# Transformer layer: relative-position attention followed by expert-choice mixture of experts

A Trainium2 kernel in raw Bass, and a series of changes to it. Each change is traced through the code, then its result is given.

The kernel runs five phases: `project`, `attend`, `output`, `choose` and `experts`. They hand most data on through DRAM tensors such as d_stack, d_v and d_ctx. In `attend` the engines work head by head at different leads: relative-position tables are made LEAD = 5 heads ahead, copied by the scalar engine into `skew_in`, written by SP to a ring of d_skew slots and read back skewed into `bias` NEXT = 3 heads ahead. The pool and vector engines mask and complete those blocks, and the tensor and vector engines add them to the scores before the softmax. Counting semaphores order the work across engines: `after` is a wait, and `settled` is the same wait followed, inside a loop, by one increment of `passed`.

## The inputs

The reference program's inputs, by name, type and shape:

~~~text
x: float32 [32, 512, 256, 4]
L0_tok_weight: float32 [256, 4]
L0_tok_weighted_sum: float32 [256, 256]
L0_attn_Wq: float32 [256, 256]
L0_attn_bq: float32 [256]
L0_attn_Wk: float32 [256, 256]
L0_attn_bk: float32 [256]
L0_attn_Wv: float32 [256, 256]
L0_attn_bv: float32 [256]
L0_attn_Wo: float32 [256, 256]
L0_attn_bo: float32 [256]
L0_attn_Wpk: float32 [256, 256]
L0_attn_bpk: float32 [256]
L0_attn_Wpq: float32 [256, 256]
L0_attn_bpq: float32 [256]
L0_attn_rel_emb: float32 [128, 256]
L0_attn_ln_g: float32 [256]
L0_attn_ln_b: float32 [256]
L0_ffn_router_w: float32 [256, 8]
L0_ffn_router_b: float32 [8]
L0_ffn_w1: float32 [8, 256, 1024]
L0_ffn_b1: float32 [8, 1024]
L0_ffn_w2: float32 [8, 1024, 256]
L0_ffn_b2: float32 [8, 256]
~~~

## The kernel

This version passes the check below. Parts that the changes do not touch are left out, as marked.

~~~python
from contextlib import ExitStack
import numpy as np
import concourse.bass as bass
from concourse import mybir
F32 = mybir.dt.float32
BF16 = mybir.dt.bfloat16
I32 = mybir.dt.int32
U32 = mybir.dt.uint32
ALU = mybir.AluOpType
ACT = mybir.ActivationFunctionType
AX = mybir.AxisListType
P = 128
S = 512
H = 256
ND = 4
NH = 16
HD = H // NH
QT = S // P
HC = H // P
SPAN = 64
NP = 2 * SPAN
DFF = 1024
NE = 8
TOPK = 512
FC = DFF // P
CT = TOPK // P
EPS = 1e-5
SCALE = float(1.0 / np.sqrt(np.float32(HD * 3)))
TLOW = P
TW = 2 * TLOW
ROW = QT * TW + P
PITCH = 2 * ROW
AHEAD = 4
SLOTS = 6
SIDE_A = (0, 0, 1, 0, 2, 1)
SIDE_B = (0, 1, 0, 2, 0, 1)
ST = SLOTS * HD
PLAIN = 3
KW = S + S // 2
SW = S + KW
RING = 8
LEAD = 5
NEXT = 3
SCORED = 4
SH = 2
SR = 4
GH = 4
NG = NH // GH
NS = NH // SH
VROW = HD + 1
CROW = 32
XG = H + NE
BITS = 30
def after(eng, sem, count):
    if not isinstance(count, int) or count > 0:
        eng.wait_ge(sem, count)
def settled(eng, sem, count, passed):
    after(eng, sem, count)
    if not isinstance(count, int):
        eng.sem_inc(passed, 1)
# ... lines 61 to 65 left out
    if steps > 1:
        body(steps - 1, True)
def build(nc, io, B):
    T = B * S
    NT = T // P
    with ExitStack() as top:
        def sem(name):
            return top.enter_context(nc.semaphore(name))
        def dram(name, shape, dt=F32):
            return nc.dram_tensor(name, shape, dt).ap()
        passed = sem("passed")
        d_tab = dram("d_tab", (2, 3, H, TW), BF16)
        d_stack = dram("d_stack", (B, SLOTS, H, SW), BF16)
        d_plain = dram("d_plain", (PLAIN, NH, TW), BF16)
        d_kterm = dram("d_kterm", (B, 3, NH, KW), BF16)
        d_v = dram("d_v", (B, S, NH * VROW))
        d_h = dram("d_h", (B, S, H))
        d_skew = dram("d_skew", (RING, P, PITCH))
        d_ctx = dram("d_ctx", (B, NG, P, S))
        d_share = dram("d_share", (B, NH, S))
        d_xg = dram("d_xg", (T, XG))
        d_scores = dram("d_scores", (P, NE, NT))
        d_floor = dram("d_floor", (P, 2))
        with ExitStack() as ctx:
            project(nc, io, B, ctx, sem, passed, d_tab, d_plain, d_stack, d_kterm, d_v, d_h)
        with ExitStack() as ctx:
            attend(nc, io, B, ctx, sem, passed, d_tab, d_plain, d_stack, d_kterm, d_v, d_skew, d_ctx)
        with ExitStack() as ctx:
            scores = ctx.enter_context(nc.sbuf_tensor("scores", [P, NE, NT], F32))
            with ExitStack() as inner:
                output(nc, io, B, inner, sem, passed, scores, d_h, d_ctx, d_share, d_xg)
            chosen = ctx.enter_context(nc.sbuf_tensor("chosen", [P, NE, CT], U32))
            w1, w2, b2 = (ctx.enter_context(nc.sbuf_tensor(name, shape, F32)) for name, shape in (
# ... lines 99 to 108 left out
def project(nc, io, B, ctx, sem, passed, d_tab, d_plain, d_stack, d_kterm, d_v, d_h):
    def sb(name, shape, dt=F32):
        return ctx.enter_context(nc.sbuf_tensor("p_" + name, shape, dt))
    def ps(name, shape):
        return ctx.enter_context(nc.psum_tensor("p_ps_" + name, shape, F32))
# ... lines 114 to 124 left out
    with ExitStack() as tctx:
        def tsb(name, shape, dt=F32):
            return tctx.enter_context(nc.sbuf_tensor("t_" + name, shape, dt))
        def tps(name, shape):
            return tctx.enter_context(nc.psum_tensor("t_ps_" + name, shape, F32))
# ... lines 130 to 152 left out
        t_in, t_const, t_dve, t_pe, t_pool, t_out = (
            sem("t_" + n) for n in ("in", "const", "dve", "pe", "pool", "out"))
        loads = [
            (ws, io["wsT"].rearrange("(c p) o -> p c o", p=P)),
# ... lines 157 to 170 left out
        with nc.Block() as block:
            @block.sync
            def _(sp):
                for dst, src in loads:
                    sp.dma_start(dst[:], src).then_inc(t_in, 16)
                for u in range(2):
                    sp.dma_start(xt[:, u], xT[u].rearrange("d (c p) s -> p (d c) s", p=P)).then_inc(x_in[u], 16)
                sp.wait_ge(t_dve, 26)
                for w in range(2):
                    for c in range(HC):
                        sp.dma_start(d_tab[w, :, c * P:(c + 1) * P, :].rearrange("t p x -> p t x"),
                                     parts[:, w, c]).then_inc(t_out, 16)
                sp.dma_start(d_plain.rearrange("t h x -> h t x"), plain_parts[:]).then_inc(t_out, 16)
                sp.wait_ge(t_out, 16 * (2 * HC + 1))
            @block.gpsimd
            def _(pool):
                nc.gpsimd.memset(minus_half[:], -0.5).then_inc(t_const, 1)
                pool.wait_ge(t_const, 1)
                pool.wait_ge(t_dve, 3)
                nc.gpsimd.tensor_tensor(rstd[:, 1:2], rstd[:, 0:1], minus_half[:, 0:1],
                                        ALU.pow).then_inc(t_pool, 1)
# ... lines 192 to 246 left out
            def _(pe):
                pe.wait_ge(t_dve, 6)
                for c in range(HC):
                    mm = pe.transpose(t_turn[:, c * P:(c + 1) * P], rel[:, c * P:(c + 1) * P], ident[:])
                mm.then_inc(t_pe, 1)
                pe.wait_ge(t_dve, 7)
                for w in range(2):
                    for c in range(HC):
                        mm = pe.matmul(t_pos[:, w], relT[:, c], wp[:, w, c], start=(c == 0),
                                       stop=(c == HC - 1))
                mm.then_inc(t_pe, 1)
                pe.wait_ge(t_dve, 8)
                for w in range(2):
                    for c in range(HC):
                        of = pos[:, w, c * P:(c + 1) * P]
                        pe.matmul(t_end[:, w, c], of, ends[:], start=True, stop=True)
                        mm = pe.matmul(t_tab[:, w * HC + c, 0:TW], of, pick[:, w], start=True, stop=True)
                mm.then_inc(t_pe, 1)
                pe.wait_ge(t_dve, 19)
                for c in range(HC):
                    pe.matmul(t_low[0:NH, 0:TW], own_low[:, c], tab_q[:, c], start=(c == 0), stop=(c == HC - 1))
                for c in range(HC):
                    mm = pe.matmul(t_low[:, TW:TW + 1], kterm_w[:, c], consts[:, 0, c, 0:1], start=(c == 0),
                                   stop=(c == HC - 1))
                mm.then_inc(t_pe, 1)
# ... lines 272 to 279 left out
    rest_q, rest_k = sb("rest_q", [P, HC, S]), sb("rest_k", [P, HC, KW])
    part_q = sb("part_q", [P, 2, 3, HC, S], BF16)
    part_k = sb("part_k", [P, 2, 3, HC, KW], BF16)
    full_t = sb("full_t", [2 * NH, S])
    part_t = sb("part_t", [2 * NH, 3, S], BF16)
# ... lines 285 to 287 left out
    m_qk = ps("m_qk", [P, 2, S])
    m_v = ps("m_v", [P, 2, H])
    m_t = ps("m_t", [2 * NH, S])
    (h_done, h_kept, st_done, mo_done, ve_done, rs_done, xn_done, turn_done, turnA, turnD,
     qk_done, qk_kept, t_done, t_kept, low_done, mid_done, parts_done, v_done, v_kept,
     v_const) = (sem("p_" + n) for n in (
         "h_done", "h_kept", "st_done", "mo_done", "ve_done", "rs_done", "xn_done", "turn_done",
         "turnA", "turnD", "qk_done", "qk_kept", "t_done", "t_kept", "low_done", "mid_done",
         "parts_done", "v_done", "v_kept", "v_const"))
    h_out = [sem(f"p_h_out{u}") for u in range(2)]
    v_out, t_out = sem("p_v_out"), sem("p_t_out")
    parts_out = [sem(f"p_parts_out{u}") for u in range(2)]
    DMAS = 2 * SLOTS
    CH = 2 * HC
    pairs = B // 2
    with nc.Block() as block:
        @block.sync
        def _(sp):
            def body(i, last):
                for u in range(2):
                    n = 2 * i + u
                    if not last:
                        settled(sp, h_done, 2 * (n + 1), passed)
                        sp.dma_start(xt[:, u], xT[n + 2].rearrange("d (c p) s -> p (d c) s", p=P)
                                     ).then_inc(x_in[u], 16)
                    settled(sp, h_kept, 2 * (n + 1), passed)
                    sp.dma_start(d_h[n].rearrange("(t p) o -> p t o", p=P), h_sb[:, u]).then_inc(h_out[u], 16)
                    settled(sp, v_kept, 2 * (n + 1), passed)
                    sp.dma_start(d_v[n].rearrange("(t p) o -> p t o", p=P),
                                 v_sb[:].rearrange("p t h r -> p t (h r)")).then_inc(v_out, 16)
                    settled(sp, parts_done, (CH + 1) * (n + 1), passed)
                    for j in range(SLOTS):
                        to = d_stack[n, j].rearrange("(c p) x -> p c x", p=P)
                        sp.dma_start(to[:, :, 0:S], part_q[:, u, SIDE_A[j]]).then_inc(parts_out[u], 16)
                        sp.dma_start(to[:, :, S:SW], part_k[:, u, SIDE_B[j]]).then_inc(parts_out[u], 16)
                    to = d_kterm[n].rearrange("t h x -> h t x")
                    sp.dma_start(to[:, :, 0:S], part_t[0:NH]).then_inc(t_out, 16)
                    sp.dma_start(to[:, :, S:], part_t[NH:, :, 0:KW - S]).then_inc(t_out, 16)
            peeled(sp, pairs, body)
            sp.wait_ge(v_out, 16 * B)
            sp.wait_ge(t_out, 32 * B)
            for u in range(2):
                sp.wait_ge(parts_out[u], 16 * DMAS * pairs)
                sp.wait_ge(h_out[u], 16 * pairs)
        @block.tensor
        def _(pe):
            def mixing(n, i, u, t):
# ... lines 335 to 390 left out
            def body(i, last):
                batch(2 * i, i, 0, True)
                batch(2 * i + 1, i, 1, not last)
            peeled(pe, pairs, body)
        @block.scalar
        def _(act):
# ... lines 397 to 403 left out
            def keep_turned(n):
                after(act, turn_done, HC * n + 1)
                nc.scalar.activation(xnT[:, 0], m_turn[:, 0], ACT.Identity).then_inc(turnA, 1)
            def keep_qk(n, i, u, m):
                c = m % HC
                if m == 0:
                    after(act, parts_out[u], 16 * DMAS * i)
                if m == HC:
                    after(act, t_done, n)
# ... lines 413 to 415 left out
                if m < HC:
                    nc.scalar.activation(full_q[:, c], src, ACT.Identity, bias=qk_bias[:, 0, c:c + 1])
                    ins = nc.scalar.activation(part_q[:, u, 0, c], src, ACT.Identity,
                                               bias=qk_bias[:, 0, c:c + 1])
                else:
                    for out in (full_k[:, c], part_k[:, u, 0, c]):
                        nc.scalar.activation(out[:, 0:S], src, ACT.Identity, bias=qk_bias[:, 2, c:c + 1])
                        ins = nc.scalar.activation(out[:, S:], src[:, 0:KW - S], ACT.Identity,
# ... lines 424 to 444 left out
            def body(i, last):
                batch(2 * i, i, 0, True)
                batch(2 * i + 1, i, 1, not last)
            peeled(act, pairs, body)
        @block.gpsimd
        def _(pool):
            nc.gpsimd.memset(v_sb[:, :, :, HD:HD + 1], 1.0).then_inc(v_const, 1)
            def power(n):
                after(pool, ve_done, n + 1)
                nc.gpsimd.tensor_tensor(rstd[:], var_eps[:], minus_half[:], ALU.pow).then_inc(rs_done, 1)
            def lower(n, u, m):
                c = m % HC
                after(pool, qk_kept, CH * n + m + 1)
                after(pool, parts_done, (CH + 1) * (n - 1) + m + 1 if not isinstance(n, int) or n else 0)
                left, full, part = ((rest_q[:, c], full_q[:, c], part_q[:, u, 0, c]) if m < HC else
                                    (rest_k[:, c], full_k[:, c], part_k[:, u, 0, c]))
                nc.gpsimd.tensor_tensor(left, full, part, ALU.subtract).then_inc(low_done, 1)
            def batch(n, u, more):
                for m in range(CH):
                    lower(n, u, m)
                if more:
                    power(n + 1)
                after(pool, t_kept, n + 1)
                nc.gpsimd.tensor_tensor(full_t[:], full_t[:], part_t[:, 0], ALU.subtract).then_inc(low_done, 1)
            power(0)
            def body(i, last):
                batch(2 * i, 0, True)
                batch(2 * i + 1, 1, not last)
            peeled(pool, pairs, body)
        @block.vector
        def _(dve):
# ... lines 476 to 479 left out
            def spread_of(n):
                settled(dve, st_done, QT * (n + 1), passed)
                for t in range(QT):
                    nc.vector.bn_aggr(moments[:, t], stats[:, t]).then_inc(mo_done, 1)
# ... lines 484 to 495 left out
            def keep_v(n, half):
# ... lines 497 to 499 left out
                nc.vector.tensor_tensor(
                    v_sb[:, 2 * half:2 * half + 2, :, 0:HD],
                    m_v[:].rearrange("p t (h d) -> p t h d", d=HD),
                    bv_row[:].rearrange("p (h d) -> p h d", d=HD).unsqueeze(1).to_broadcast([P, 2, NH, HD]),
                    ALU.add).then_inc(v_kept, 1)
            def split(n, u, m):
                c = m % HC
                after(dve, low_done, (CH + 1) * n + m + 1)
                if m < HC:
                    a, mid, low = rest_q[:, c], part_q[:, u, 1, c], part_q[:, u, 2, c]
                elif m < CH:
                    a, mid, low = rest_k[:, c], part_k[:, u, 1, c], part_k[:, u, 2, c]
                else:
                    a, mid, low = full_t[:], part_t[:, 1], part_t[:, 2]
# ... lines 514 to 541 left out
def attend(nc, io, B, ctx, sem, passed, d_tab, d_plain, d_stack, d_kterm, d_v, d_skew, d_ctx):
    def sb(name, shape, dt=F32):
        return ctx.enter_context(nc.sbuf_tensor("a_" + name, shape, dt))
    def ps(name, shape, dt=F32):
        return ctx.enter_context(nc.psum_tensor("a_ps_" + name, shape, dt))
    SLOT, ORIGIN, RAW, BACK = 28, 2 + 7, (0, 12), 2 + AHEAD * 28
    RIGHT, LEFT, OTHER, HOLES = (1, 11, 9), (-7, -1, 5), -5, (-6, 20)
    ident = sb("ident", [P, P])
    past = sb("past", [P, 2, P], I32)
    tabs = sb("tabs", [ST + 3 + PLAIN, 2, NH, TW], BF16)
    stack = sb("stack", [ST + 3 + PLAIN, SR, SH, SW], BF16)
    skew_in = sb("skew_in", [P, 2, 2, QT, TW])
    bias = sb("bias", [P, BACK + 2, P])
    high = sb("high", [P, AHEAD, 2, QT - 1])
    scored = sb("scored", [P, SCORED, QT, S])
    top_of = sb("top_of", [P, 2, QT])
    probsT = sb("probsT", [P, GH, QT, S])
    values = sb("values", [P, 2, QT, NH // 2, VROW])
    ctx_sb = sb("ctx_sb", [P, 2, S])
    m_tab = ps("m_tab", [P, 2, 2, TW])
    m_s = ps("m_s", [P, 2, S])
    m_t = ps("m_t", [P, 2, S])
    m_ctx = ps("m_ctx", [P, S])
    m_past = ps("m_past", [P, 2, P], I32)
    const_in, past_in, zeroed, zeroed_p, past_kept = (
        sem("a_" + n) for n in ("const_in", "past_in", "zeroed", "zeroed_p", "past_kept"))
    stack_in = [sem(f"a_stack_in{u}") for u in range(SR)]
    values_in = [sem(f"a_values_in{u}") for u in range(2)]
    skew_out = [sem(f"a_skew_out{u}") for u in range(2)]
    bias_in = [sem(f"a_bias_in{u}") for u in range(AHEAD)]
    (tab_done, tab_kept, high_kept, parted, filled, s_done, s_kept, lowered, turn_done, turned,
     pv_done, ctx_kept, ctx_out) = (sem("a_" + n) for n in (
         "tab_done", "tab_kept", "high_kept", "parted", "filled", "s_done", "s_kept", "lowered",
         "turn_done", "turned", "pv_done", "ctx_kept", "ctx_out"))
    STACKS = SLOTS + 1
    HEADS = B * NH
    PARTS = 5
    TURN = 2
    KEPT = TURN + 2 * GH - 1
    scratch = d_skew.tensor
    flat = bias[:]
    def blocks(first, *dims):
        return bass.AP(flat.tensor, flat.offset + first * P, [list(flat.ap[0]), *([a * P, c] for a, c in dims), [1, P]])
    def origin(hh):
        return ORIGIN + hh % AHEAD * SLOT
    def turned_at(g, j, k):
        a, c = (k, j) if g % 2 else (j, k)
        return probsT[:, a, c]
    def early(b, hh, lag):
        return isinstance(b, int) and b == 0 and hh < lag
    with nc.Block() as block:
        @block.sync
        def _(sp):
            sp.dma_start(ident[:], io["ident"]).then_inc(const_in, 16)
            sp.dma_start(past[:], io["past"]).then_inc(past_in, 16)
            for w in range(2):
                for j in range(SLOTS):
                    part = (SIDE_B if w == 0 else SIDE_A)[j]
                    sp.dma_start(tabs[j * HD:(j + 1) * HD, w],
                                 d_tab[w, part].rearrange("(h d) x -> d h x", d=HD)).then_inc(const_in, 16)
            sp.wait_ge(zeroed_p, 2)
            sp.dma_start(tabs[ST + 3:, 1], d_plain).then_inc(const_in, 16)
            def load_stack(b, g):
                u = g % SR
                for j in range(SLOTS):
                    sp.dma_start(stack[j * HD:(j + 1) * HD, u],
                                 d_stack[b, j, g * SH * HD:(g + 1) * SH * HD].rearrange("(h d) x -> d h x", d=HD)
                                 ).then_inc(stack_in[u], 16)
                sp.dma_start(stack[ST:ST + 3, u, :, S:], d_kterm[b, :, g * SH:(g + 1) * SH]
                             ).then_inc(stack_in[u], 16)
            def load_values(b, half):
                sp.dma_start(values[:, half],
                             d_v[b].rearrange("(t p) x -> p t x", p=P)[
                                 :, :, half * NH // 2 * VROW:(half + 1) * NH // 2 * VROW]
                             .rearrange("p t (h r) -> p t h r", r=VROW)).then_inc(values_in[half], 16)
            def write_tables(n, hh, par):
                u, slot = par % 2, par % RING
                settled(sp, tab_kept, 4 * (n + 1), passed)
                sp.dma_start(bass.AP(scratch, slot * P * PITCH, [[PITCH + 1, P], [ROW, 2], [1, QT * TW]]),
                             skew_in[:, u].rearrange("p w t x -> p w (t x)")).then_inc(skew_out[u], 16)
            def read_tables(n, b, hh):
                u, v, slot = hh % 2, hh % AHEAD, hh % RING
                settled(sp, skew_out[u], 16 * (NH // 2 * b + hh // 2 + 1), passed)
                settled(sp, s_kept, QT * (n - AHEAD + 1), passed)
                raw = bass.AP(flat.tensor, flat.offset + origin(hh) * P,
                              [list(flat.ap[0]), [(RAW[1] - RAW[0]) * P, 2], [1, 7 * P]])
                sp.dma_start(raw, bass.AP(scratch, slot * P * PITCH + P, [[PITCH, P], [ROW, 2], [1, 7 * P]])
                             ).then_inc(bias_in[v], 16)
            def store_ctx(b, g):
                settled(sp, ctx_kept, NG * b + g + 1, passed)
                to = d_ctx[b, g] if g >= 0 else d_ctx[b - 1, NG + g]
                sp.dma_start(to, ctx_sb[:, g % 2]).then_inc(ctx_out, 16)
            sp.wait_ge(zeroed_p, 4)
            for g in range(SR - 1):
                load_stack(0, g)
            load_values(0, 0)
# ... lines 638 to 642 left out
            def body(b, last):
                for hh in range(NH):
                    n = NH * b + hh
                    if not (last and hh + NEXT >= NH):
                        m = hh + NEXT
                        read_tables(n + NEXT, b + m // NH, m % NH)
                    if hh % SH == 0:
                        g = hh // SH + SR - 1
                        if not (last and g >= NS):
                            settled(sp, s_done, QT * n, passed)
                            load_stack(b + g // NS, g % NS)
                    if not (last and hh + LEAD >= NH):
                        write_tables(n + LEAD, (hh + LEAD) % NH, hh + LEAD)
                    if hh == TURN + GH and not early(b, hh, NH):
                        settled(sp, pv_done, n - hh, passed)
                        load_values(b, 1)
                    if hh == NH // 2 + TURN + GH and not last:
                        settled(sp, pv_done, n - TURN - GH, passed)
                        load_values(b + 1, 0)
                    if hh % GH == (KEPT + 1) % GH and not early(b, hh, KEPT):
# ... lines 663 to 665 left out
                store_ctx(B - 1, g)
            sp.wait_ge(ctx_out, 16 * NG * B)
        @block.gpsimd
        def _(pool):
            for at in (0, BACK):
                nc.gpsimd.memset(bias[:, at:at + 2], 0.0).then_inc(zeroed, 1)
            for v in range(AHEAD):
                for at in HOLES:
                    nc.gpsimd.memset(bias[:, origin(v) + at], 0.0).then_inc(zeroed, 1)
            def keep_high(n, par):
                u, v = par % 2, par % AHEAD
                after(pool, filled, 2 * (n - AHEAD + 1))
                settled(pool, tab_kept, 4 * (n + 1), passed)
                ends = skew_in[:, u, 0, 1:QT, 0:1]
                step = QT * TW + TW - 1 - TW
                nc.gpsimd.tensor_copy(high[:, v], bass.AP(ends.tensor, ends.offset, [
                    list(ends.ap[0]), [step, 2], [TW, QT - 1]])).then_inc(high_kept, 1)
            def part(n, b, hh):
                v = hh % AHEAD
                settled(pool, bias_in[v], 16 * (NH // AHEAD * b + hh // AHEAD + 1), passed)
                r = origin(hh)
                for out, of, right, count in (
                        ((RIGHT[1], 1), 3, True, 1), ((RIGHT[2], 1), 5, True, 1), ((LEFT[0], LEFT[1] - LEFT[0]), 1, False, 2),
                        ((OTHER, 1), RAW[1] + 1, False, 3), ((RIGHT[0], 1), 1, True, 1)):
                    if out[0] == RIGHT[0]:
                        settled(pool, parted, PARTS * (n + 1) - 1, passed)
                    sign = 1 if right else -1
                    nc.gpsimd.affine_select(
                        blocks(r + out[0], (out[1], count)), blocks(r + of, (2, count)),
                        pattern=[[0, count], [-sign, P]], base=0, channel_multiplier=sign,
                        compare_op=ALU.is_gt if right else ALU.is_ge, fill=none).then_inc(parted, 1)
            none = pool.to_reg(0.0)
            for m in range(LEAD):
                keep_high(m, m)
                if m >= LEAD - NEXT:
                    part(m - LEAD + NEXT, 0, m - LEAD + NEXT)
            def body(b, last):
                for hh in range(NH):
                    n = NH * b + hh
                    if not (last and hh + NEXT >= NH):
                        part(n + NEXT, b + (hh + NEXT) // NH, (hh + NEXT) % NH)
                    if not (last and hh + LEAD >= NH):
                        keep_high(n + LEAD, hh + LEAD)
            peeled(pool, B, body)
        @block.tensor
        def _(pe):
            def tables(n, b, hh, part):
                g, w, half = hh // SH, part % 2, part // 2
                if hh % SH == 0 and part == 0:
                    after(pe, stack_in[g % SR], 16 * STACKS * (NS // SR * b + g // SR + 1))
                after(pe, tab_kept, 4 * n + part - 1)
                for k in range(2):
                    at = (S if w else 0) + (2 * half + k) * P
                    rows = ST + 3 + PLAIN if w else ST
                    mm = pe.matmul(m_tab[:, w, k], stack[0:rows, g % SR, hh % SH, at:at + P], tabs[0:rows, w, hh],
                                   start=True, stop=True)
                mm.then_inc(tab_done, 1)
            def scores(n, hh, t):
# ... lines 724 to 726 left out
                bank = m_s[:, t % 2]
                row = stack[0:ST + 3, hh // SH % SR, hh % SH]
                q = row[:, t * P:(t + 1) * P]
                far = max(0, t - 1) * P
# ... lines 731 to 748 left out
                mm.then_inc(turn_done, 1)
            def context(n, b, g, k):
                half = g // (NG // 2)
                if k == 0:
                    if g % (NG // 2) == 0:
                        after(pe, values_in[half], 16 * (b + 1))
                    after(pe, ctx_kept, NG * b + g)
                after(pe, turned, QT * (n + GH - 1) + k + 1)
                for j in range(GH):
                    mm = pe.matmul(m_ctx[j * CROW:j * CROW + VROW], values[:, half, k, (g * GH + j) % (NH // 2)],
                                   turned_at(g, j, k), start=(k == 0), stop=(k == QT - 1), skip_group_check=True)
                mm.then_inc(pv_done, 1)
            pe.wait_ge(const_in, 16 * (2 + 2 * SLOTS))
            pe.wait_ge(zeroed_p, 4)
            for m in range(LEAD):
                for part in range(4):
                    tables(m, 0, m, part)
            def body(b, last):
                for hh in range(NH):
                    n, m = NH * b + hh, hh + LEAD
                    for t in range(QT):
                        scores(n, hh, t)
                        if t == 0 and not early(b, hh, TURN + GH):
                            k, at = (hh - TURN) % GH, hh - TURN - (hh - TURN) % GH - GH
                            context(n - TURN - k - GH, b - 1 if at < 0 else b, at % NH // GH, k)
# ... lines 774 to 786 left out
        def _(act):
            def keep_tables(n, par, part):
# ... lines 789 to 793 left out
                nc.scalar.activation(skew_in[:, u, w, 2 * half:2 * half + 2], m_tab[:, w], ACT.Identity
                                     ).then_inc(tab_kept, 1)
            def exponent(n, hh, k):
                after(act, turn_done, QT * n + k + 1)
# ... lines 798 to 818 left out
            peeled(act, B, body)
            for lag in range(TURN, 0, -1):
                for k in range(QT):
                    exponent(HEADS - lag, NH - lag, k)
            for g in (NG - 2, NG - 1):
                keep_context(B - 1, g)
        @block.vector
        def _(dve):
            nc.vector.memset(tabs[ST:, 1], 0.0).then_inc(zeroed_p, 1)
            nc.vector.memset(m_ctx[:], 0.0).then_inc(zeroed_p, 1)
            nc.vector.memset(stack[ST:, 0, :, 0:2 * S], 1.0).then_inc(zeroed_p, 1)
            nc.vector.memset(stack[ST:, 1:, :, 0:2 * S], 1.0).then_inc(zeroed_p, 1)
            dve.wait_ge(past_in, 16)
            nc.vector.tensor_copy(m_past[:], past[:]).then_inc(past_kept, 1)
            dve.wait_ge(zeroed, 2 + AHEAD * len(HOLES))
            dve.wait_ge(past_kept, 1)
            def fill(n, hh):
                v, r = hh % AHEAD, origin(hh)
                after(dve, high_kept, n + 1)
                settled(dve, parted, PARTS * (n + 1), passed)
                for w, (at, step) in enumerate(((LEFT[0], LEFT[1] - LEFT[0]), (RAW[1] + 1, 2))):
                    nc.vector.copy_predicated(
                        blocks(r + at, (step, QT - 1)), m_past[:, w].unsqueeze(1).to_broadcast([P, QT - 1, P]),
                        high[:, v, w].unsqueeze(2).to_broadcast([P, QT - 1, P])).then_inc(filled, 1)
            def add_bias(n, hh, t):
                r = origin(hh)
                if t == 0:
                    after(dve, filled, 2 * (n + 1))
                    after(dve, turn_done, QT * (n - SCORED + 1))
                settled(dve, s_done, QT * n + t + 1, passed)
                extra = (blocks(r, (BACK - r, 2), (1, 2)), blocks(r + LEFT[0], (9, QT)), blocks(r + HOLES[0], (5, QT)),
                         blocks(0, (r + LEFT[2], 2), (1, 2)))[t]
# ... lines 851 to 855 left out
            def lower(n, hh, t):
                at = scored[:, hh % SCORED, t]
                settled(dve, s_kept, QT * n + t + 1, passed)
                nc.vector.tensor_scalar(at, at, top_of[:, hh % 2, t:t + 1], None, ALU.subtract).then_inc(lowered, 1)
            fill(0, 0)
# ... lines 861 to 871 left out
def wait_tables(eng, skew_out, n, hh):
    if not (isinstance(n, int) and n < 2):
        eng.wait_ge(skew_out[hh % 2], 8 * (n - hh % 2))
def output(nc, io, B, ctx, sem, passed, scores, d_h, d_ctx, d_share, d_xg):
    def sb(name, shape, dt=F32):
        return ctx.enter_context(nc.sbuf_tensor("o_" + name, shape, dt))
    def ps(name, shape):
        return ctx.enter_context(nc.psum_tensor("o_ps_" + name, shape, F32))
# ... lines 880 to 894 left out
    sums = sb("sums", [rows, each, S])
    const_in, half_set = sem("o_const_in"), sem("o_half_set")
    sums_in, inverted = sem("o_sums_in"), sem("o_inverted")
    sums_out = [sem(f"o_sums_out{u}") for u in range(2)]
# ... lines 899 to 909 left out
    LOADS = 1 + 2 * HC
    SOFT = 6
    pairs = B // 2
    with nc.Block() as block:
        @block.sync
        def _(sp):
            first = d_ctx[0, 0, HD]
            for e in range(each):
                sp.dma_start(sums[:, e], bass.AP(first.tensor, first.offset + e * rows * CROW * S,
                                                 [[CROW * S, rows], [1, S]])).then_inc(sums_in, 16)
            for dst, src in consts:
                sp.dma_start(dst, src).then_inc(const_in, 16)
            def load_inputs(n, u):
                sp.dma_start(h_in[:, u], d_h[n].rearrange("(t p) o -> p t o", p=P)).then_inc(batch_in[u], 16)
                for c in range(HC):
                    at = d_ctx[n, c * (NG // HC)]
                    sp.dma_start(c_in[:, u, c], bass.AP(at.tensor, at.offset,
                                                        [[CROW * S, NH // HC], [S, HD], [1, S]])
                                 ).then_inc(batch_in[u], 16)
            def load_shares(n, u):
                for c in range(HC):
                    of = d_share[n, c * (NH // HC)]
                    sp.dma_start(shares[:, u, c], bass.AP(of.tensor, of.offset, [[S, NH // HC], [0, HD], [1, S]])
                                 ).then_inc(batch_in[u], 16)
            for u in range(2):
# ... lines 935 to 945 left out
            def store_xg(n, u):
                settled(sp, xg_done, n + 1, passed)
                sp.dma_start(d_xg.rearrange("(b t p) o -> b p t o", t=QT, p=P)[n], xg[:, u]
                             ).then_inc(xg_stored[u], 16)
            def body(i, last):
                for u in range(2):
                    n = 2 * i + u
                    settled(sp, h_done, n + 1, passed)
                    if not last:
                        load_inputs(n + 2, u)
# ... lines 956 to 965 left out
        @block.gpsimd
        def _(pool):
            nc.gpsimd.memset(minus_half[:], -0.5).then_inc(half_set, 1)
            pool.wait_ge(half_set, 1)
            pool.wait_ge(const_in, 16 * len(consts))
            def scale_context(n, i, u):
                after(pool, batch_in[u], 16 * LOADS * (i + 1))
                after(pool, o_done, n - 1)
                nc.gpsimd.tensor_tensor(ctxn[:, u], c_in[:, u], shares[:, u], ALU.mult).then_inc(scaled, 1)
            def add_bias(n, u):
                nc.gpsimd.tensor_tensor(h_in[:, u], h_in[:, u], bo_row[:].unsqueeze(1).to_broadcast([P, QT, H]),
                                        ALU.add).then_inc(h_added, 1)
            def power(n):
                after(pool, ve_done, n + 1)
                nc.gpsimd.tensor_tensor(rstd[:], var_eps[:], minus_half[:], ALU.pow).then_inc(rs_done, 1)
            for u in range(2):
                scale_context(u, 0, u)
                add_bias(u, u)
            power(0)
            def body(i, last):
                for u in range(2):
                    n = 2 * i + u
                    if not last:
                        scale_context(n + 2, i + 1, u)
                    if not (last and u == 1):
                        power(n + 1)
                    if not last:
                        add_bias(n + 2, u)
            peeled(pool, pairs, body)
        @block.tensor
        def _(pe):
# ... lines 997 to 1012 left out
            def route(n):
# ... lines 1014 to 1019 left out
                mm.then_inc(r_done, 1)
            pe.wait_ge(const_in, 16 * len(consts))
            for u in range(2):
                project_out(u, u)
# ... lines 1024 to 1032 left out
        def _(act):
            def body(i, last):
                for u in range(2):
                    n = 2 * i + u
                    for c in range(HC):
                        after(act, turn_done, HC * n + c + 1)
                        after(act, r_done, n)
                        nc.scalar.activation(xT[:, c], m_turn[:, c], ACT.Identity).then_inc(turned, 1)
                    after(act, soft, SOFT * n + 3)
                    nc.scalar.activation(expd[:], logits[:], ACT.Exp).then_inc(exp_done, 1)
            peeled(act, pairs, body)
        @block.vector
        def _(dve):
            dve.wait_ge(sums_in, 16 * each)
            for e in range(each):
                nc.vector.reciprocal(sums[:, e], sums[:, e]).then_inc(inverted, 1)
            dve.wait_ge(const_in, 16 * len(consts))
            def moments_of(n, i, u):
                after(dve, o_done, n + 1)
# ... lines 1052 to 1096 left out
def choose(nc, io, NT, ctx, sem, passed, scores, chosen, d_scores, d_floor, load_expert):
    def sb(name, shape, dt=F32):
        return ctx.enter_context(nc.sbuf_tensor("c_" + name, shape, dt))
    def ps(name, shape):
        return ctx.enter_context(nc.psum_tensor("c_ps_" + name, shape, F32))
    ET = NE * NT
# ... lines 1103 to 1106 left out
    CH = P // NE
# ... lines 1108 to 1118 left out
    LOW = 32
    HIGH = TOPK // LOW
# ... lines 1121 to 1129 left out
    GB = min(ET, S)
# ... lines 1131 to 1135 left out
    ROUND = 5
    START = 4
    with nc.Block() as block:
        @block.sync
        def _(sp):
            sp.dma_start(d_scores, scores[:]).then_inc(scores_out, 16)
            for dst, src in ((before_f, io["before"]), (iota, io["iota"]), (place, io["place"]),
                             (group, io["group"])):
                sp.dma_start(dst[:], src).then_inc(c_in, 16)
            sp.wait_ge(scores_out, 16)
            for e in range(NE):
                sp.dma_start(spread[e * CH:(e + 1) * CH],
                             d_scores.rearrange("(c r) e t -> e c r t", c=CH)[e]).then_inc(spread_in, 16)
            for e in range(2):
                load_expert(sp, e, e)
            sp.wait_ge(c_dve, START + ROUND * BITS + 2)
            sp.dma_start(d_floor, pair[:]).then_inc(floor_out, 16)
            sp.wait_ge(floor_out, 16)
            sp.dma_start(floors[:], d_floor.partition_broadcast(P)).then_inc(floors_in, 16)
        @block.tensor
        def _(pe):
            pe.wait_ge(c_dve, START)
            with pe.Fori(0, BITS, 1) as r:
                after(pe, c_dve, START + ROUND * r + 2)
                pe.matmul(m_count[:], group[:], held[:], start=True, stop=True).then_inc(c_pe, 1)
            base = START + ROUND * BITS
            pe.wait_ge(c_dve, base + 1)
            pe.matmul(m_count[:], group[:], held[:], start=True, stop=True).then_inc(c_pe, 1)
            for stage, ready in ((0, base + 4), (1, base + 11)):
                pe.wait_ge(c_dve, ready)
                flat = mask[:].rearrange("p e t -> p (e t)")
                for g in range(ET // GB):
                    pe.matmul(m_below[:, g], before[:], flat[:, g * GB:(g + 1) * GB], start=True, stop=True)
                    mm = pe.matmul(m_all[:, g], ones[:], flat[:, g * GB:(g + 1) * GB], start=True, stop=True)
                mm.then_inc(c_pe, 1)
            for e in range(NE):
                pe.wait_ge(c_hot, 4 * (e + 1))
                for t in range(NT):
                    mm = pe.matmul(m_list[:, e], hot_low[:, e % 2, :, t], what[:, e % 2, :, :, t],
                                   start=(t == 0), stop=(t == NT - 1), skip_group_check=True)
                mm.then_inc(c_listed, 1)
# ... lines 1177 to 1259 left out
def experts(nc, io, T, ctx, sem, passed, chosen, d_xg, w1, w2, b2, w_in, load_expert):
    def sb(name, shape, dt=F32):
        return ctx.enter_context(nc.sbuf_tensor("e_" + name, shape, dt))
    def ps(name, shape):
        return ctx.enter_context(nc.psum_tensor("e_ps_" + name, shape, F32))
# ... lines 1265 to 1277 left out
    W = 3
    with nc.Block() as block:
        @block.sync
        def _(sp):
            sp.dma_start(ident[:], io["ident"]).then_inc(const_in, 16)
            sp.dma_start(b1[:], io["b1T"]).then_inc(const_in, 16)
            def body(i, last):
                for u in range(2):
                    if not last:
                        settled(sp, ready, CT * (2 * i + u + 1), passed)
                        load_expert(sp, 2 * i + u + 2, u)
            peeled(sp, NE // 2, body)
        @block.gpsimd
        def _(pool):
            def gather(e, i, u):
                settled(pool, picked, e + 1, passed)
                for c in range(CT):
                    nc.gpsimd.indirect_dma_start(
                        out=rows[:, u, c], out_offset=None, in_=d_xg,
                        in_offset=bass.IndirectOffsetOnAxis(ap=index[:, u, c:c + 1], axis=0)
                    ).then_inc(rows_in[u], 16)
            def add_to_out(e, u):
                for c in range(CT):
                    settled(pool, ready, CT * e + c + 1, passed)
                    nc.gpsimd.indirect_dma_start(
                        out=out_rows, out_offset=bass.IndirectOffsetOnAxis(ap=index[:, u, c:c + 1], axis=0),
                        in_=result[:, u, c], in_offset=None, compute_op=ALU.add).then_inc(added, 16)
                settled(pool, added, 16 * CT * (e + 1), passed)
            gather(0, 0, 0)
            def body(i, last):
                gather(2 * i + 1, i, 1)
                add_to_out(2 * i, 0)
                if not last:
                    gather(2 * i + 2, i + 1, 0)
                add_to_out(2 * i + 1, 1)
            peeled(pool, NE // 2, body)
        @block.tensor
        def _(pe):
            pe.wait_ge(const_in, 32)
            def turn(e, i, u):
                after(pe, rows_in[u], 16 * CT * (i + 1))
# ... lines 1319 to 1349 left out
        def _(act):
            act.wait_ge(const_in, 32)
            def keep_turned(e):
                after(act, turn_done, HC * e + 1)
                nc.scalar.activation(rowsT[:, 0], m_turn[:, 0], ACT.Identity).then_inc(turnA, 1)
            keep_turned(0)
            def body(i, last):
                for u in range(2):
                    e = 2 * i + u
                    after(act, two_done, CT * e)
                    for f in range(FC):
                        after(act, one_done, FC * e + f + 1)
                        nc.scalar.activation(hidden[:, f], m_1[:, f % 2], ACT.Relu,
                                             bias=b1[:, e, f:f + 1]).then_inc(one_kept, 1)
                    if not (last and u == 1):
                        keep_turned(e + 1)
            body(0, False)
            for i in range(1, NE // 2):
                body(i, i == NE // 2 - 1)
# ... lines 1369 to 1429 left out
def kernel(**inputs):
# ... lines 1431 to 1433 left out
    B = g["x"].shape[0]
# ... lines 1435 to 1445 left out
    io = {k: nc.dram_tensor("in_" + k, a.shape, mybir.dt.from_np(a.dtype), kind="ExternalInput").ap()
          for k, a in arrays.items()}
    io["out"] = nc.dram_tensor("out", (B, S, H), F32, kind="ExternalOutput").ap()
# ... lines 1449 to 1452 left out
~~~

## The check

Each version is built for the chip and then run in the instruction-level simulator with its race detector on. The run must end, and the outputs must be finite and agree with the reference within bounds. A version can fail by a data race (a PSUM bank conflict among them), a semaphore race, a deadlock, NaN or inf, wrong values, a read of memory that it has not written, or a refusal by the build. The simulator fills memory that was never written with NaN and refuses most reads of bytes that still belong to an earlier tile.

## Change 1, to the kernel above

This one passes the check and is taken as given; some later changes start from it.

~~~diff
--- before.py
+++ after.py
@@ -38,7 +38,7 @@
 PLAIN = 3
 KW = S + S // 2
 SW = S + KW
-RING = 8
+RING = 4
 LEAD = 5
 NEXT = 3
 SCORED = 4
@@ -682,7 +682,7 @@
                     list(ends.ap[0]), [step, 2], [TW, QT - 1]])).then_inc(high_kept, 1)
             def part(n, b, hh):
                 v = hh % AHEAD
-                settled(pool, bias_in[v], 16 * (NH // AHEAD * b + hh // AHEAD + 1), passed)
+                after(pool, bias_in[v], 16 * (NH // AHEAD * b + hh // AHEAD + 1))
                 r = origin(hh)
                 for out, of, right, count in (
                         ((RIGHT[1], 1), 3, True, 1), ((RIGHT[2], 1), 5, True, 1), ((LEFT[0], LEFT[1] - LEFT[0]), 1, False, 2),
~~~

## Change 2, on top of change 1

~~~diff
--- before.py
+++ after.py
@@ -563,8 +563,7 @@
     m_t = ps("m_t", [P, 2, S])
     m_ctx = ps("m_ctx", [P, S])
     m_past = ps("m_past", [P, 2, P], I32)
-    const_in, past_in, zeroed, zeroed_p, past_kept = (
-        sem("a_" + n) for n in ("const_in", "past_in", "zeroed", "zeroed_p", "past_kept"))
+    const_in, zeroed, zeroed_p, past_kept = (sem("a_" + n) for n in ("const_in", "zeroed", "zeroed_p", "past_kept"))
     stack_in = [sem(f"a_stack_in{u}") for u in range(SR)]
     values_in = [sem(f"a_values_in{u}") for u in range(2)]
     skew_out = [sem(f"a_skew_out{u}") for u in range(2)]
@@ -593,7 +592,7 @@
         @block.sync
         def _(sp):
             sp.dma_start(ident[:], io["ident"]).then_inc(const_in, 16)
-            sp.dma_start(past[:], io["past"]).then_inc(past_in, 16)
+            sp.dma_start(past[:], io["past"]).then_inc(const_in, 16)
             for w in range(2):
                 for j in range(SLOTS):
                     part = (SIDE_B if w == 0 else SIDE_A)[j]
@@ -675,7 +674,7 @@
             def keep_high(n, par):
                 u, v = par % 2, par % AHEAD
                 after(pool, filled, 2 * (n - AHEAD + 1))
-                settled(pool, tab_kept, 4 * (n + 1), passed)
+                after(pool, tab_kept, 4 * (n + 1))
                 ends = skew_in[:, u, 0, 1:QT, 0:1]
                 step = QT * TW + TW - 1 - TW
                 nc.gpsimd.tensor_copy(high[:, v], bass.AP(ends.tensor, ends.offset, [
@@ -758,7 +757,7 @@
                     mm = pe.matmul(m_ctx[j * CROW:j * CROW + VROW], values[:, half, k, (g * GH + j) % (NH // 2)],
                                    turned_at(g, j, k), start=(k == 0), stop=(k == QT - 1), skip_group_check=True)
                 mm.then_inc(pv_done, 1)
-            pe.wait_ge(const_in, 16 * (2 + 2 * SLOTS))
+            pe.wait_ge(const_in, 16 * (3 + 2 * SLOTS))
             pe.wait_ge(zeroed_p, 4)
             for m in range(LEAD):
                 for part in range(4):
@@ -828,7 +827,7 @@
             nc.vector.memset(m_ctx[:], 0.0).then_inc(zeroed_p, 1)
             nc.vector.memset(stack[ST:, 0, :, 0:2 * S], 1.0).then_inc(zeroed_p, 1)
             nc.vector.memset(stack[ST:, 1:, :, 0:2 * S], 1.0).then_inc(zeroed_p, 1)
-            dve.wait_ge(past_in, 16)
+            dve.wait_ge(const_in, 32)
             nc.vector.tensor_copy(m_past[:], past[:]).then_inc(past_kept, 1)
             dve.wait_ge(zeroed, 2 + AHEAD * len(HOLES))
             dve.wait_ge(past_kept, 1)
~~~

The change drops past_in, counts the load of past on const_in with the vector engine waiting for 32 and the tensor engine for one transfer more, and makes keep_high's tab_kept wait an `after`. Two things are to be checked: whether const_in at 32 means that past has landed whole when m_past is copied, and whether keep_high reads skew_in only after tab_kept covers that head.

SP issues the loads of `ident` and `past` and then twelve `tabs` loads with no wait between them, each with `.then_inc(const_in, 16)`. Each has 128 or 16 rows outermost, so sixteen engines each add one when their own share has landed, independently of one another (the Trainium skill, "DMA: Bandwidth & Descriptors"). const_in is a sum over all these transfers. Sixteen from `ident`, fifteen from `past` and one from a `tabs` load, on an engine already through its share of `past`, make 32 with one share of `past` still missing. `dve.wait_ge(const_in, 32)` can then pass, and `nc.vector.tensor_copy(m_past[:], past[:])` reads rows that have not arrived. The tensor engine's `16 * (3 + 2 * SLOTS)` = 240 is the total of all fifteen loads, so that wait is exact.

In `keep_high`, `after(pool, tab_kept, 4 * (n + 1))` keeps the `wait_ge` and the count of `settled`. Four activations a head each add one on the scalar engine's FIFO queue, so the copy still follows head n's fourth. The unordered read is that of `past`.

Verdict: it fails with a semaphore race.

Result: the version failed with a semaphore race.

~~~text
SemaphoreRace: DVE (I-8048) waits for semaphore $135 a_const_in >= 32, which can be met by SP (I-1795) (incremented it to 16), SP (I-1796) (incremented it to 32) and also by SP (I-1801) (incremented it to 112), SP (I-1802) (incremented it to 128): on hardware the wait may pass after either.
~~~

## Change 3, on top of change 1

~~~diff
--- before.py
+++ after.py
@@ -563,8 +563,7 @@
     m_t = ps("m_t", [P, 2, S])
     m_ctx = ps("m_ctx", [P, S])
     m_past = ps("m_past", [P, 2, P], I32)
-    const_in, past_in, zeroed, zeroed_p, past_kept = (
-        sem("a_" + n) for n in ("const_in", "past_in", "zeroed", "zeroed_p", "past_kept"))
+    const_in, zeroed, zeroed_p, past_kept = (sem("a_" + n) for n in ("const_in", "zeroed", "zeroed_p", "past_kept"))
     stack_in = [sem(f"a_stack_in{u}") for u in range(SR)]
     values_in = [sem(f"a_values_in{u}") for u in range(2)]
     skew_out = [sem(f"a_skew_out{u}") for u in range(2)]
@@ -593,7 +592,7 @@
         @block.sync
         def _(sp):
             sp.dma_start(ident[:], io["ident"]).then_inc(const_in, 16)
-            sp.dma_start(past[:], io["past"]).then_inc(past_in, 16)
+            sp.dma_start(past[:], io["past"]).then_inc(const_in, 16)
             for w in range(2):
                 for j in range(SLOTS):
                     part = (SIDE_B if w == 0 else SIDE_A)[j]
@@ -682,7 +681,7 @@
                     list(ends.ap[0]), [step, 2], [TW, QT - 1]])).then_inc(high_kept, 1)
             def part(n, b, hh):
                 v = hh % AHEAD
-                after(pool, bias_in[v], 16 * (NH // AHEAD * b + hh // AHEAD + 1))
+                settled(pool, bias_in[v], 16 * (NH // AHEAD * b + hh // AHEAD + 1), passed)
                 r = origin(hh)
                 for out, of, right, count in (
                         ((RIGHT[1], 1), 3, True, 1), ((RIGHT[2], 1), 5, True, 1), ((LEFT[0], LEFT[1] - LEFT[0]), 1, False, 2),
@@ -758,7 +757,7 @@
                     mm = pe.matmul(m_ctx[j * CROW:j * CROW + VROW], values[:, half, k, (g * GH + j) % (NH // 2)],
                                    turned_at(g, j, k), start=(k == 0), stop=(k == QT - 1), skip_group_check=True)
                 mm.then_inc(pv_done, 1)
-            pe.wait_ge(const_in, 16 * (2 + 2 * SLOTS))
+            pe.wait_ge(const_in, 16 * (3 + 2 * SLOTS))
             pe.wait_ge(zeroed_p, 4)
             for m in range(LEAD):
                 for part in range(4):
@@ -828,7 +827,7 @@
             nc.vector.memset(m_ctx[:], 0.0).then_inc(zeroed_p, 1)
             nc.vector.memset(stack[ST:, 0, :, 0:2 * S], 1.0).then_inc(zeroed_p, 1)
             nc.vector.memset(stack[ST:, 1:, :, 0:2 * S], 1.0).then_inc(zeroed_p, 1)
-            dve.wait_ge(past_in, 16)
+            dve.wait_ge(const_in, 32)
             nc.vector.tensor_copy(m_past[:], past[:]).then_inc(past_kept, 1)
             dve.wait_ge(zeroed, 2 + AHEAD * len(HOLES))
             dve.wait_ge(past_kept, 1)
~~~

The change drops past_in, counts the load of past on const_in with adjusted waits on the vector and tensor engines, and makes the bias_in wait in part a `settled` again. Two things are to be checked: whether each d_skew slot has been read before write_tables refills it, given the wait in part, and whether const_in at 32 means that past has landed whole when m_past is copied.

Head m is written to slot m % 4 in trip m - 5, and head m - 4 was read from it in trip m - 7, both issued by SP. The write of row p ends by 127 + 1152 + 1024 = 2303 of PITCH = 2304 floats, so each row meets only itself. The 128-row transfers split alike over sixteen engines; on one engine's ring the earlier descriptor has finished reading when the later completes. In `part`, `settled` makes the same `wait_ge` on bias_in[v] and increments passed only behind it. The slot holds.

On const_in, SP issues `ident`, then `past`, then twelve `tabs` loads without a wait, 16 increments each. A transfer's increments come one from each of sixteen engines as its share lands, and no engine waits for another. One that has finished its share of `past` can add the increment of a `tabs` load while another still owes `past`: 16 + 15 + 1 = 32. `dve.wait_ge(const_in, 32)` counts increments and cannot tell whose they are. It can pass early, and the copy into m_past then reads `past` before it has landed whole.

Verdict: it fails with a semaphore race.

Result: the version failed with a semaphore race.

~~~text
SemaphoreRace: DVE (I-8080) waits for semaphore $135 a_const_in >= 32, which can be met by SP (I-1795) (incremented it to 16), SP (I-1796) (incremented it to 32) and also by SP (I-1801) (incremented it to 112), SP (I-1802) (incremented it to 128): on hardware the wait may pass after either.
~~~

## Change 4, to the kernel above

~~~diff
--- before.py
+++ after.py
@@ -43,7 +43,7 @@
 NEXT = 3
 SCORED = 4
 SH = 2
-SR = 4
+SR = 8
 GH = 4
 NG = NH // GH
 NS = NH // SH
@@ -75,7 +75,7 @@
             return nc.dram_tensor(name, shape, dt).ap()
         passed = sem("passed")
         d_tab = dram("d_tab", (2, 3, H, TW), BF16)
-        d_stack = dram("d_stack", (B, SLOTS, H, SW), BF16)
+        d_stack = dram("d_stack", (B, NH, ST, SW), BF16)
         d_plain = dram("d_plain", (PLAIN, NH, TW), BF16)
         d_kterm = dram("d_kterm", (B, 3, NH, KW), BF16)
         d_v = dram("d_v", (B, S, NH * VROW))
@@ -297,7 +297,7 @@
     h_out = [sem(f"p_h_out{u}") for u in range(2)]
     v_out, t_out = sem("p_v_out"), sem("p_t_out")
     parts_out = [sem(f"p_parts_out{u}") for u in range(2)]
-    DMAS = 2 * SLOTS
+    DMAS = 2 * SLOTS * HC
     CH = 2 * HC
     pairs = B // 2
     with nc.Block() as block:
@@ -317,9 +317,10 @@
                                  v_sb[:].rearrange("p t h r -> p t (h r)")).then_inc(v_out, 16)
                     settled(sp, parts_done, (CH + 1) * (n + 1), passed)
                     for j in range(SLOTS):
-                        to = d_stack[n, j].rearrange("(c p) x -> p c x", p=P)
-                        sp.dma_start(to[:, :, 0:S], part_q[:, u, SIDE_A[j]]).then_inc(parts_out[u], 16)
-                        sp.dma_start(to[:, :, S:SW], part_k[:, u, SIDE_B[j]]).then_inc(parts_out[u], 16)
+                        for c in range(HC):
+                            to = d_stack[n, c * NH // HC:(c + 1) * NH // HC, j * HD:(j + 1) * HD]
+                            sp.dma_start(to[:, :, 0:S], part_q[:, u, SIDE_A[j], c]).then_inc(parts_out[u], 16)
+                            sp.dma_start(to[:, :, S:SW], part_k[:, u, SIDE_B[j], c]).then_inc(parts_out[u], 16)
                     to = d_kterm[n].rearrange("t h x -> h t x")
                     sp.dma_start(to[:, :, 0:S], part_t[0:NH]).then_inc(t_out, 16)
                     sp.dma_start(to[:, :, S:], part_t[NH:, :, 0:KW - S]).then_inc(t_out, 16)
@@ -573,7 +574,7 @@
      pv_done, ctx_kept, ctx_out) = (sem("a_" + n) for n in (
          "tab_done", "tab_kept", "high_kept", "parted", "filled", "s_done", "s_kept", "lowered",
          "turn_done", "turned", "pv_done", "ctx_kept", "ctx_out"))
-    STACKS = SLOTS + 1
+    STACKS = 2
     HEADS = B * NH
     PARTS = 5
     TURN = 2
@@ -603,10 +604,8 @@
             sp.dma_start(tabs[ST + 3:, 1], d_plain).then_inc(const_in, 16)
             def load_stack(b, g):
                 u = g % SR
-                for j in range(SLOTS):
-                    sp.dma_start(stack[j * HD:(j + 1) * HD, u],
-                                 d_stack[b, j, g * SH * HD:(g + 1) * SH * HD].rearrange("(h d) x -> d h x", d=HD)
-                                 ).then_inc(stack_in[u], 16)
+                sp.dma_start(stack[0:ST, u], d_stack[b, g * SH:(g + 1) * SH].rearrange("h r x -> r h x")
+                             ).then_inc(stack_in[u], 16)
                 sp.dma_start(stack[ST:ST + 3, u, :, S:], d_kterm[b, :, g * SH:(g + 1) * SH]
                              ).then_inc(stack_in[u], 16)
             def load_values(b, half):
~~~

The change doubles the slots of stack to eight, stores d_stack by head with all ST rows together, and so splits its writes by c and merges its loads into one transfer. Two things are to be checked: whether part_q and part_k land at the head and row that load_stack reads, and whether the waits on parts_out and stack_in cover exactly the transfers now issued.

Partition p of `part_q[:, u, SIDE_A[j], c]` is channel 128c + p: head 8c + p // 16, depth p % 16. Its target, `d_stack[n, c * NH // HC:(c + 1) * NH // HC, j * HD:(j + 1) * HD]`, is 8 heads by 16 rows, the same 128 rows in the same order. `part_k` fills columns 512 to 1280 of the same rows. `load_stack` turns heads 2g and 2g + 1 to `r h x`, so partition 16j + d receives part j, depth d.

The loops issue 6 * 2 * 2 = 24 transfers a batch, and DMAS = 2 * SLOTS * HC is 24 in the wait of `keep_qk` and in SP's final wait. `load_stack` issues two, and STACKS is 2. With NS // SR = 1 and g // SR = 0, slot g needs 32 * (b + 1), one load a batch. In `body` a load refills the slot of the group before hh // 2, behind `settled(sp, s_done, QT * n, passed)`, which covers both its heads. `stack` takes 40960 bytes a partition; the tensors of `attend` sum to 208768, under 208 KiB.

Verdict: it passes the check.

Result: the version passed the check.
